# A change to a kernel

A Trainium2 kernel in raw Bass. Each change is traced through the code before it is run; then its result is given, and at the end why.

## The inputs

From the reference program:

~~~python
kernel_name = 'mk_hybrid_d1_jaxref_r8_64bb93'
~~~

The reference program's inputs, by name, type and shape:

~~~text
L0_attn_a_x: float32 [8, 512, 128]
L0_attn_a_Wq: float32 [128, 128]
L0_attn_a_Wk: float32 [128, 128]
L0_attn_a_Wv: float32 [128, 128]
L0_attn_a_Wb: float32 [16, 128]
L0_attn_a_Wo: float32 [128, 128]
L0_attn_a_conv_q: float32 [128, 4]
L0_attn_a_conv_k: float32 [128, 4]
L0_attn_a_conv_v: float32 [128, 4]
L0_attn_a_o_norm_w: float32 [8]
L0_attn_b_Wq: float32 [128, 128]
L0_attn_b_Wk: float32 [128, 128]
L0_attn_b_Wv: float32 [128, 128]
L0_attn_b_Wo: float32 [128, 128]
L0_attn_b_bo: float32 [128]
L0_ffn_Wg: float32 [128, 8]
L0_ffn_W1: float32 [8, 128, 256]
L0_ffn_W2: float32 [8, 256, 128]
~~~

## The kernel

This version passes the check below. Parts that the changes do not touch are left out, as marked.

~~~python
from contextlib import ExitStack
import concourse.bass as bass
from concourse import mybir
F32 = mybir.dt.float32
ALU = mybir.AluOpType
ACT = mybir.ActivationFunctionType
AX_X = mybir.AxisListType.X
B, L, D = 8, 512, 128
H, HD = 16, 8
KC = 4
E, FF = 8, 256
CH = 64
NCH = L // CH
NT = B * CH
J = NT // 128
NB = CH // 2
FC = FF // 128
HV = HD + 1
NP = H // 2
LN_EPS, DELTA_EPS, LIN_EPS = 1e-5, 1e-6, 1e-5
QSCALE = float(HD) ** -0.5
def due(count):
    return not isinstance(count, int) or count > 0
def held(eng, count):
    return count if isinstance(count, int) else eng.snap(eng.to_reg(count))
def bc(ap, axis, n):
    ap = ap.unsqueeze(axis)
    shape = list(ap.shape)
    shape[axis] = n
    return ap.to_broadcast(shape)
def build(nc, d, out):
    with ExitStack() as ctx:
        def sb(name, shape):
            return ctx.enter_context(nc.sbuf_tensor(name, shape, F32))
        def sem(name):
            return ctx.enter_context(nc.semaphore(name))
        ident = sb("ident", [128, 128])
# ... lines 38 to 40 left out
        state_mask = sb("state_mask", [128, H, HV])
        head_mask = sb("head_mask", [128, HD])
        wqkv = sb("wqkv", [128, 3, D])
        conv = sb("conv", [128, 3, KC, D])
        wtap = sb("wtap", [128, 3, KC, D])
        wbeta = sb("wbeta", [128, H])
        wo_a = sb("wo_a", [128, D])
# ... lines 48 to 56 left out
        w2 = sb("w2", [128, E, FC, D])
        eps_ln = sb("eps_ln", [128, 1])
        eps_on = sb("eps_on", [128, 1])
        one_col = sb("one_col", [128, 1])
        x_in = sb("x_in", [128, J, D])
        bn6 = sb("bn6", [128, J, 6])
        mv = sb("mv", [128, J, 2])
# ... lines 64 to 68 left out
        beta_T = sb("beta_T", [H, NT])
        sq = sb("sq", [128, 2, NT])
        rqk = sb("rqk", [128, 2, NT])
        pin = sb("pin", [128, 3, HD, CH])
        beta_p = sb("beta_p", [128, CH])
        q_p = sb("q_p", [128, HD, CH])
        k_p = sb("k_p", [128, HD, CH])
        nkb = sb("nkb", [128, HD, CH])
        prod_mem = sb("prod_mem", [128, CH * HD * HV])
        prod = prod_mem[:].rearrange("p (t m e) -> p t m e", t=CH, m=HD)
        u = sb("u", [128, NB, 2, HD])
        hist_mem = sb("hist_mem", [128, (NB + 1) * HD * HD * 3])
        hist = hist_mem[:].rearrange("p (n m d s) -> p n m d s", n=NB + 1, m=HD, d=HD)
        dots = sb("dots", [128, 2, NB, HD])
        ng = sb("ng", [128, NB])
        nqk = sb("nqk", [128, NB])
        oq_mem = sb("oq_mem", [128, NB * HD * HD])
        oq = oq_mem[:].rearrange("p (n m d) -> p n m d", n=NB, m=HD)
        ofix = sb("ofix", [128, NB, HD])
        o_p = sb("o_p", [128, HD, CH])
        o_T = sb("o_T", [128, NT])
        osq = sb("osq", [128, NT])
# ... lines 91 to 132 left out
        x3 = oq_mem[:, 2 * NT:3 * NT].rearrange("p (j d) -> p j d", j=J)
        bank = ctx.enter_context(nc.psum_tensor("bank", [128, 8, 512], F32))
        TB, QB, KB, MB, XB, ZB, YB = 0, 1, 2, 3, 4, 5, 7
        s_qkv = nc.dram_tensor("s_qkv", [3, B, D, CH], F32, kind="Internal").ap()
        s_beta = nc.dram_tensor("s_beta", [B, H, CH], F32, kind="Internal").ap()
        s_o = nc.dram_tensor("s_o", [B, H, HD, CH], F32, kind="Internal").ap()
        s_x = nc.dram_tensor("s_x", [NCH, 128, J * D], F32, kind="Internal").ap()
        go, w_loaded, taps_ready = sem("go"), sem("w_loaded"), sem("taps_ready")
        pool_ready = sem("pool_ready")
# ... lines 142 to 146 left out
        beta_ready, silu_ready = sem("beta_ready"), sem("silu_ready")
        squared, norms, norm_max = sem("squared"), sem("norms"), sem("norm_max")
        norm_log, norm_ready, qk_ready = sem("norm_log"), sem("norm_ready"), sem("qk_ready")
        qkv_stored, pairs_loaded = sem("qkv_stored"), sem("pairs_loaded")
        pairs_taken, dot_ready = sem("pairs_taken"), sem("dot_ready")
        scal_ready, step, o_part = sem("scal_ready"), sem("step"), sem("o_part")
        o_ready, o_stored, o_loaded = sem("o_ready"), sem("o_stored"), sem("o_loaded")
        o_squared, o_norms, o_log = sem("o_squared"), sem("o_norms"), sem("o_log")
        o_rnorm, on_ready, o_projected = sem("o_rnorm"), sem("on_ready"), sem("o_projected")
        xr_loaded = sem("xr_loaded")
# ... lines 157 to 172 left out
        lin_transposed, linT_ready, lin_projected = sem("lin_transposed"), sem("linT_ready"), sem("lin_projected")
        x3_ready = sem("x3_ready")
        psum_inv = sem("psum_inv")
        WEIGHTS = [(ident, d["ident"]), (wqkv, d["wqkv"]), (conv, d["conv"]), (wbeta, d["wbeta"]),
                   (ones_block, d["ones_block"]), (wo_a, d["wo_a"]), (onorm, d["onorm"]), (wg, d["wg"]),
                   (lower, d["lower"]), (w1, d["w1"]), (w2, d["w2"]), (causal, d["causal"]),
                   (state_mask, d["state_mask"]), (head_mask, d["head_mask"]), (wqk_b, d["wqk_b"]),
                   (wv_b, d["wv_b"]), (wo_b, d["wo_b"]), (bo_row, d["bo_row"])]
        ALL_W = 16 * len(WEIGHTS)
        block = ctx.enter_context(nc.Block())
        @block.sync
        def _(sp):
            def load_x(c):
                taken = held(sp, J * c)
                sp.wait_ge(go, 1)
                if due(taken):
                    sp.wait_ge(xn_ready, taken)
                sp.dma_start(x_in[:].rearrange("p j d -> p (j d)"), d["x"][c]).then_inc(x_loaded, 16)
            def pairs(c):
                one, two, three = held(sp, c + 1), held(sp, 2 * (c + 1)), held(sp, 3 * (c + 1))
                read, stored, taken = held(sp, 16 * 4 * c), held(sp, 16 * 4 * (c + 1)), held(sp, 5 * c)
                sp.wait_ge(go, 1)
                sp.wait_ge(qk_ready, two)
                sp.wait_ge(silu_ready, three)
                sp.wait_ge(beta_ready, one)
                if due(read):
                    sp.wait_ge(pairs_loaded, read)
                for z in range(3):
                    sp.dma_start(s_qkv[z].rearrange("b p t -> p b t"),
                                 qkv[:, z, :].rearrange("p (b t) -> p b t", b=B)).then_inc(qkv_stored, 16)
                sp.dma_start(s_beta.rearrange("b h t -> h b t"),
                             beta_T[:].rearrange("h (b t) -> h b t", b=B)).then_inc(qkv_stored, 16)
                sp.wait_ge(go, 1)
                sp.wait_ge(qkv_stored, stored)
                if due(taken):
                    sp.wait_ge(pairs_taken, taken)
                for z in range(3):
                    sp.dma_start(pin[:, z].rearrange("p d t -> p (d t)"),
                                 s_qkv[z].rearrange("b (h d) t -> (b h) (d t)", h=H)).then_inc(pairs_loaded, 16)
                sp.dma_start(beta_p[:], s_beta.rearrange("b h t -> (b h) t")).then_inc(pairs_loaded, 16)
            def heads_out(c):
                last, this, stored = held(sp, c), held(sp, c + 1), held(sp, 16 * (c + 1))
                sp.wait_ge(go, 1)
                sp.wait_ge(o_ready, this)
                sp.dma_start(s_o.rearrange("b h m t -> (b h) (m t)"),
                             o_p[:].rearrange("p m t -> p (m t)")).then_inc(o_stored, 16)
                sp.wait_ge(go, 1)
                if due(last):
                    sp.wait_ge(x1_ready, last)
                sp.dma_start(x_r[:].rearrange("p j d -> p (j d)"), d["x"][c]).then_inc(xr_loaded, 16)
                sp.wait_ge(go, 1)
                sp.wait_ge(o_stored, stored)
                if due(last):
                    sp.wait_ge(on_ready, last)
                sp.dma_start(o_T[:].rearrange("p (b t) -> p b t", b=B),
                             s_o.rearrange("b h m t -> (h m) b t")).then_inc(o_loaded, 16)
            def store_mid(c):
                this = held(sp, c + 1)
                sp.wait_ge(go, 1)
                sp.wait_ge(x2_ready, this)
                sp.dma_start(s_x[c], x2[:].rearrange("p j d -> p (j d)")).then_inc(x2_stored, 16)
            def load_mid(c):
                last, stored = held(sp, c), held(sp, 16 * (c + 1))
                sp.wait_ge(go, 1)
                sp.wait_ge(x2_stored, stored)
                if due(last):
                    sp.wait_ge(x3_ready, last)
                sp.dma_start(x_b[:].rearrange("p j d -> p (j d)"), s_x[c]).then_inc(xb_loaded, 16)
# ... lines 241 to 246 left out
            for dst, src in WEIGHTS:
                sp.dma_start(dst[:], src).then_inc(w_loaded, 16)
            load_x(1)
            pairs(0)
            load_x(2)
            pairs(1)
            heads_out(0)
            load_x(3)
            pairs(2)
            store_mid(0)
            with sp.Fori(2, NCH - 2) as i:
                heads_out(i - 1)
                load_x(i + 2)
                pairs(i + 1)
                store_mid(i - 1)
            heads_out(NCH - 3)
            pairs(NCH - 1)
            store_mid(NCH - 3)
            heads_out(NCH - 2)
            store_mid(NCH - 2)
            heads_out(NCH - 1)
            store_mid(NCH - 1)
            load_mid(0)
            load_mid(1)
# ... lines 271 to 277 left out
        def _(pool):
            nc.gpsimd.memset(one_col[:], 1.0).then_inc(go, 1)
            nc.gpsimd.memset(xnT[:, :, 0:KC - 1], 0.0).then_inc(pool_ready, 1)
            nc.gpsimd.memset(eps_ln[:], LN_EPS).then_inc(pool_ready, 1)
            nc.gpsimd.memset(eps_on[:], DELTA_EPS).then_inc(pool_ready, 1)
            nc.gpsimd.memset(ones_row[:], 1.0).then_inc(pool_ready, 1)
            nc.gpsimd.memset(state[:].rearrange("p b h e -> p (b h e)"), 0.0).then_inc(pool_ready, 1)
            nc.gpsimd.memset(v_bd[:].rearrange("p b n r e -> p (b n r e)"), 0.0).then_inc(pool_ready, 1)
            pool.wait_ge(pool_ready, 6)
            for par in range(2):
                nc.gpsimd.memset(v_bd[64 * par:64 * par + 64, :, :, par, HD], 1.0).then_inc(pool_ready, 1)
        POOL_ALL = 8
        @block.scalar
        def _(act):
            def prep_rstd(c):
                act.wait_ge(mv_ready, J * (c + 1))
                nc.scalar.activation(rstd[:], mv[:, :, 1], ACT.Ln, bias=eps_ln[:]).then_inc(rstd_log, 1)
                act.wait_ge(rstd_log, c + 1)
                nc.scalar.activation(rstd[:], rstd[:], ACT.Exp, scale=-0.5).then_inc(rstd_ready, 1)
# ... lines 297 to 323 left out
            def prep_square(c):
                act.wait_ge(silu_ready, 3 * c + 2)
                nc.scalar.activation(sq[:], qkv[:, 0:2], ACT.Square).then_inc(squared, 1)
            def prep_norm(c):
                act.wait_ge(norm_max, c + 1)
                nc.scalar.activation(rqk[:], rqk[:], ACT.Ln).then_inc(norm_log, 1)
                act.wait_ge(norm_log, c + 1)
                nc.scalar.activation(rqk[:], rqk[:], ACT.Exp, scale=-0.5).then_inc(norm_ready, 1)
            def out_square(c):
                act.wait_ge(o_loaded, 16 * (c + 1))
                nc.scalar.activation(osq[:], o_T[:], ACT.Square).then_inc(o_squared, 1)
            def out_norm(c):
# ... lines 336 to 374 left out
            def moe_expert(n, e):
                if e + 2 < E:
                    moe_scale(n, e + 2)
                moe_relu(n, e)
                if e + 1 < E:
                    moe_xeT(n, e + 1)
            def moe_end(n):
                act.wait_ge(y_part, E * (n + 1))
                nc.scalar.copy(yT[:], bank[:, YB, :]).then_inc(yT_ready, 1)
            def prep(c, first=False):
                prep_rstd(c)
                prep_xnT(c, first)
                for z in range(3):
                    prep_sigmoid(c, z)
                prep_beta(c)
                prep_square(c)
                prep_norm(c)
            def out_moe(c):
                out_square(c)
                out_norm(c)
                moe_rstd(c)
                moe_xfT(c)
                moe_exp(c)
                moe_start(c)
                for e in range(E):
                    moe_expert(c, e)
                moe_end(c)
            def both(i):
                c, n = i + 1, i - 1
                prep_rstd(c)
                prep_xnT(c)
                out_square(n)
# ... lines 407 to 448 left out
            act.wait_ge(go, 1)
            act.wait_ge(pool_ready, POOL_ALL)
            prep(0, first=True)
            prep(1)
            both(1)
            with act.Fori(2, NCH - 1) as i:
                both(i)
            out_moe(NCH - 2)
            out_moe(NCH - 1)
            def lin_pre(c):
                prep_rstd(NCH + c)
                lin_xT(c)
# ... lines 461 to 501 left out
        def _(pe):
# ... lines 503 to 580 left out
            def moe_expert(n, e):
                moe_up(n, e)
                if e + 1 < E:
                    moe_xe(n, e + 1)
                if e >= 1:
                    moe_down(n, e - 1)
            def moe_end(n):
                moe_down(n, E - 1)
                pe.wait_ge(yT_ready, n + 1)
                for j in range(J):
                    last = nc.tensor.transpose(bank[:, YB, 128 * j:128 * j + 128], yT[:, 128 * j:128 * j + 128], ident[:])
                last.then_inc(y_transposed, 1)
            def prep(c):
                prep_transpose(c)
                for z in range(3):
                    prep_project(c, z)
                prep_beta(c)
                prep_norms(c)
            def out_moe(c):
                out_norms(c)
                out_project(c)
                moe_transpose(c)
                moe_route(c)
                moe_xe(c, 0)
                for e in range(E):
                    moe_expert(c, e)
                moe_end(c)
            def both(i):
                c, n = i + 1, i - 1
                prep_transpose(c)
                out_norms(n)
                prep_project(c, 0)
                out_project(n)
                prep_project(c, 1)
                moe_transpose(n)
                prep_project(c, 2)
                moe_route(n)
                prep_beta(c)
                prep_norms(c)
                moe_xe(n, 0)
                for e in range(E):
                    moe_expert(n, e)
                moe_end(n)
            pe.wait_ge(w_loaded, ALL_W)
            pe.wait_ge(pool_ready, POOL_ALL)
            pe.wait_ge(taps_ready, 2)
            prep(0)
            prep(1)
            both(1)
            with pe.Fori(2, NCH - 1) as i:
                both(i)
            out_moe(NCH - 2)
            out_moe(NCH - 1)
            def lin_project(c):
                pe.wait_ge(xnT_ready, NCH + c + 1)
                if due(3 * c):
# ... lines 637 to 716 left out
            def lin_pre(c):
                prep_transpose(NCH + c)
# ... lines 719 to 775 left out
        def _(dve):
# ... lines 777 to 789 left out
            def prep_stats(c):
                dve.wait_ge(x_loaded, 16 * (c + 1))
                stats(x_in, bn6, mv, bn_done, mv_ready, c)
            def prep_xn(c):
                dve.wait_ge(rstd_ready, c + 1)
                if due(c):
                    dve.wait_ge(xn_transposed, c)
                normed(xn, x_in, mv, rstd, xn_ready)
            def prep_silu(c, z):
                dve.wait_ge(sig_ready, 3 * c + z + 1)
                if z == 0:
                    if due(16 * 4 * c):
                        dve.wait_ge(qkv_stored, 16 * 4 * c)
                tt(qkv[:, z], bank[:, (QB, KB, QB)[z], :], sig[:, z], ALU.mult).then_inc(silu_ready, 1)
            def prep_norm_max(c):
                dve.wait_ge(norms, c + 1)
                ts(rqk[:], bank[:, QB:QB + 2, :], DELTA_EPS ** 2, None, ALU.max).then_inc(norm_max, 1)
            def prep_qk(c):
                dve.wait_ge(norm_ready, c + 1)
                stt(qkv[:, 0], qkv[:, 0], QSCALE, rqk[:, 0], ALU.mult, ALU.mult).then_inc(qk_ready, 1)
                tt(qkv[:, 1], qkv[:, 1], rqk[:, 1], ALU.mult).then_inc(qk_ready, 1)
            def delta_pre(c, first=False):
                dve.wait_ge(pairs_loaded, 16 * 4 * (c + 1))
                nc.vector.tensor_copy(q_p[:], pin[:, 0]).then_inc(pairs_taken, 1)
                nc.vector.tensor_copy(k_p[:], pin[:, 1]).then_inc(pairs_taken, 1)
                stt(nkb[:], pin[:, 1], -1.0, bc(beta_p[:], 1, HD), ALU.mult, ALU.mult).then_inc(pairs_taken, 1)
                tt(prod[:, :, :, HD].rearrange("p t m -> p m t"), pin[:, 2], bc(beta_p[:], 1, HD), ALU.mult
                   ).then_inc(pairs_taken, 1)
                if first:
                    nc.vector.memset(hist[:, 0, :, :, 2], 0.0).then_inc(pairs_taken, 1)
                else:
                    nc.vector.tensor_copy(hist[:, 0, :, :, 2], hist[:, NB, :, :, 2]).then_inc(pairs_taken, 1)
                dve.wait_ge(pairs_taken, 5 * c + 3)
                tt(dots[:, 0], nkb[:, :, 1::2].rearrange("p d n -> p n d"), k_p[:, :, 0::2].rearrange("p d n -> p n d"),
                   ALU.mult).then_inc(dot_ready, 1)
                tt(dots[:, 1], q_p[:, :, 0::2].rearrange("p d n -> p n d"), k_p[:, :, 1::2].rearrange("p d n -> p n d"),
                   ALU.mult).then_inc(dot_ready, 1)
                dve.wait_ge(dot_ready, 2 * c + 1)
                red(ng[:], dots[:, 0], AX_X, ALU.add).then_inc(scal_ready, 1)
                dve.wait_ge(dot_ready, 2 * c + 2)
                red(nqk[:], dots[:, 1], AX_X, ALU.add, negate=True).then_inc(scal_ready, 1)
                dve.wait_ge(pairs_taken, 5 * (c + 1))
                dve.wait_ge(scal_ready, 2 * (c + 1))
            def delta_block(c, n):
                at = 5 * (NB * c + n)
                s_in = hist[:, n, :, :, 2]
                if n:
                    if due(at):
                        dve.wait_ge(step, at)
                t = slice(2 * n, 2 * n + 2)
                tt(prod[:, t, :, 0:HD], bc(s_in, 1, 2), bc(nkb[:, :, t].rearrange("p d t -> p t d"), 2, HD), ALU.mult
                   ).then_inc(step, 1)
                dve.wait_ge(step, at + 1)
                red(u[:, n], prod[:, t], AX_X, ALU.add).then_inc(step, 1)
                dve.wait_ge(step, at + 2)
                stt(u[:, n, 1], u[:, n, 0], ng[:, n:n + 1], u[:, n, 1], ALU.mult, ALU.add).then_inc(step, 1)
                dve.wait_ge(step, at + 3)
                tt(hist[:, n, :, :, 0:2].rearrange("p m d s -> p s m d"), bc(u[:, n], 3, HD),
                   bc(k_p[:, :, t].rearrange("p d t -> p t d"), 2, HD), ALU.mult).then_inc(step, 1)
                dve.wait_ge(step, at + 4)
                red(hist[:, n + 1, :, :, 2], hist[:, n], AX_X, ALU.add).then_inc(step, 1)
            def delta_out(c):
                dve.wait_ge(step, 5 * NB * (c + 1))
                if due(16 * c):
                    dve.wait_ge(o_stored, 16 * c)
                for s in range(2):
                    if s:
                        dve.wait_ge(o_part, 5 * c + 3)
                    tt(oq, hist[:, 1:, :, :, 2], bc(q_p[:, :, s::2].rearrange("p d n -> p n d"), 2, HD), ALU.mult
                       ).then_inc(o_part, 1)
                    if s == 0:
                        tt(ofix[:], u[:, :, 1], bc(nqk[:], 2, HD), ALU.mult).then_inc(o_part, 1)
                    dve.wait_ge(o_part, 5 * c + (1, 4)[s])
                    red(o_p[:, :, s::2].rearrange("p m n -> p n m"), oq, AX_X, ALU.add).then_inc(o_part, 1)
                dve.wait_ge(o_part, 5 * (c + 1))
                o0 = o_p[:, :, 0::2].rearrange("p m n -> p n m")
                tt(o0, o0, ofix[:], ALU.add).then_inc(o_ready, 1)
            def out_on(c):
                dve.wait_ge(o_rnorm, c + 1)
                tt(on[:], o_T[:], orn[:], ALU.mult).then_inc(on_ready, 1)
            def out_residual(c):
                dve.wait_ge(o_projected, c + 1)
                dve.wait_ge(xr_loaded, 16 * (c + 1))
                tt(x1[:], x_r[:], bank[:, MB, :].rearrange("p (j d) -> p j d", j=J), ALU.add).then_inc(x1_ready, 1)
                dve.wait_ge(x1_ready, c + 1)
                stats(x1, bn6f, mvf, bnf_done, mvf_ready, c)
            def moe_xn(n, src):
                dve.wait_ge(rstdf_ready, n + 1)
                if due(E * n):
                    dve.wait_ge(xe_ready, E * n)
                normed(xf, src, mvf, rstdf, xf_ready)
# ... lines 881 to 908 left out
            def moe_residual(n, stored):
                dve.wait_ge(y_transposed, n + 1)
                if due(stored):
                    dve.wait_ge(x2_stored, stored)
                tt(x2[:], x1[:], bank[:, YB, :].rearrange("p (j d) -> p j d", j=J), ALU.add).then_inc(x2_ready, 1)
            dve.wait_ge(w_loaded, ALL_W)
            tt(wtap[:], bc(wqkv[:], 2, KC), conv[:], ALU.mult).then_inc(taps_ready, 1)
            ts(wo_n[:], wo_a[:], onorm[:], None, ALU.mult).then_inc(taps_ready, 1)
            dve.wait_ge(pool_ready, POOL_ALL)
            def prep_all(c):
                prep_stats(c)
                prep_xn(c)
                for z in range(3):
                    prep_silu(c, z)
                prep_norm_max(c)
                prep_qk(c)
            def step1(i, prep=True, moe=True, first=False):
                c, n = i + 1, i - 1
                delta_pre(i, first)
                for blk in range(NB):
                    delta_block(i, blk)
                    if prep:
                        if blk == 0:
                            prep_stats(c)
                        elif blk == 1:
                            prep_xn(c)
                        elif blk in (5, 7, 10):
                            prep_silu(c, (5, 7, 10).index(blk))
                        elif blk == 13:
                            prep_norm_max(c)
                        elif blk == 15:
                            prep_qk(c)
                    if moe:
                        if blk == 4:
                            out_on(n)
                        elif blk == 6:
                            out_residual(n)
                        elif blk == 8:
                            moe_xn(n, x1)
                        elif blk == 11:
                            moe_rank(n)
                        elif blk == 12:
                            moe_gate(n)
                delta_out(i)
                if moe:
                    moe_residual(n, 16 * n)
            prep_all(0)
            step1(0, moe=False, first=True)
            step1(1)
            with dve.Fori(2, NCH - 1) as i:
                step1(i)
            step1(NCH - 1, prep=False)
            n = NCH - 1
            out_on(n)
            out_residual(n)
            moe_xn(n, x1)
            moe_rank(n)
            moe_gate(n)
            moe_residual(n, 16 * n)
            def lin_pre(c):
                dve.wait_ge(xb_loaded, 16 * (c + 1))
                stats(x_b, bn6, mv, bn_done, mv_ready, NCH + c)
# ... lines 971 to 1063 left out
def kernel(**inputs):
# ... lines 1065 to 1075 left out
    arrays = {
# ... lines 1077 to 1081 left out
        "onorm": np.tile(a("attn_a_o_norm_w"), H)[:, None],
# ... lines 1083 to 1098 left out
    d = {k: nc.dram_tensor("in_" + k, v.shape, mybir.dt.from_np(v.dtype), kind="ExternalInput").ap()
         for k, v in arrays.items()}
    out = nc.dram_tensor("out_x", (NCH, 128, J * D), F32, kind="ExternalOutput").ap()
# ... lines 1102 to 1106 left out
~~~

## The check

Each version is built for the chip and then run in the instruction-level simulator with its race detector on. The run must end, and the outputs must be finite and agree with the reference within bounds. A version can fail by a data race, a semaphore race, a deadlock, NaN or inf, wrong values, a read of memory that it has not written, or a refusal by the build. The simulator fills memory that was never written with NaN and refuses most reads of bytes that still belong to an earlier tile.

## Change 1, to the kernel above

~~~diff
--- before.py
+++ after.py
@@ -13,7 +13,10 @@
 NCH = L // CH
 NT = B * CH
 J = NT // 128
-NB = CH // 2
+BS = 4
+NB = CH // BS
+O_GROUPS = ((0, 8), (8, 13), (13, 16))
+PAIRS = BS * (BS - 1) // 2
 FC = FF // 128
 HV = HD + 1
 NP = H // 2
@@ -41,7 +44,6 @@
         state_mask = sb("state_mask", [128, H, HV])
         head_mask = sb("head_mask", [128, HD])
         wqkv = sb("wqkv", [128, 3, D])
-        conv = sb("conv", [128, 3, KC, D])
         wtap = sb("wtap", [128, 3, KC, D])
         wbeta = sb("wbeta", [128, H])
         wo_a = sb("wo_a", [128, D])
@@ -57,6 +59,8 @@
         w2 = sb("w2", [128, E, FC, D])
         eps_ln = sb("eps_ln", [128, 1])
         eps_on = sb("eps_on", [128, 1])
+        eps_l2 = sb("eps_l2", [128, 1])
+        neg_l2 = sb("neg_l2", [128, 1])
         one_col = sb("one_col", [128, 1])
         x_in = sb("x_in", [128, J, D])
         bn6 = sb("bn6", [128, J, 6])
@@ -69,22 +73,22 @@
         beta_T = sb("beta_T", [H, NT])
         sq = sb("sq", [128, 2, NT])
         rqk = sb("rqk", [128, 2, NT])
-        pin = sb("pin", [128, 3, HD, CH])
+        pin = sb("pin", [128, 2, HD, CH])
         beta_p = sb("beta_p", [128, CH])
         q_p = sb("q_p", [128, HD, CH])
         k_p = sb("k_p", [128, HD, CH])
-        nkb = sb("nkb", [128, HD, CH])
+        wv = sb("wv", [128, 2 * HD, CH])
+        kk = sb("kk", [128, HD, PAIRS, NB])
+        wv_part = sb("wv_part", [128, 2 * HD, BS - 1, NB])
+        nw = sb("nw", [128, HD, CH])
         prod_mem = sb("prod_mem", [128, CH * HD * HV])
         prod = prod_mem[:].rearrange("p (t m e) -> p t m e", t=CH, m=HD)
-        u = sb("u", [128, NB, 2, HD])
-        hist_mem = sb("hist_mem", [128, (NB + 1) * HD * HD * 3])
+        u = sb("u", [128, NB, BS, HD])
+        hist_mem = sb("hist_mem", [128, (NB + 1) * HD * HD * (BS + 1)])
         hist = hist_mem[:].rearrange("p (n m d s) -> p n m d s", n=NB + 1, m=HD, d=HD)
-        dots = sb("dots", [128, 2, NB, HD])
-        ng = sb("ng", [128, NB])
-        nqk = sb("nqk", [128, NB])
-        oq_mem = sb("oq_mem", [128, NB * HD * HD])
-        oq = oq_mem[:].rearrange("p (n m d) -> p n m d", n=NB, m=HD)
-        ofix = sb("ofix", [128, NB, HD])
+        qk = sb("qk", [128, HD, BS, NB])
+        oq_mem = sb("oq_mem", [128, 8 * BS * HD * HD])
+        ofix = sb("ofix", [128, BS, NB, HD])
         o_p = sb("o_p", [128, HD, CH])
         o_T = sb("o_T", [128, NT])
         osq = sb("osq", [128, NT])
@@ -133,8 +137,8 @@
         x3 = oq_mem[:, 2 * NT:3 * NT].rearrange("p (j d) -> p j d", j=J)
         bank = ctx.enter_context(nc.psum_tensor("bank", [128, 8, 512], F32))
         TB, QB, KB, MB, XB, ZB, YB = 0, 1, 2, 3, 4, 5, 7
-        s_qkv = nc.dram_tensor("s_qkv", [3, B, D, CH], F32, kind="Internal").ap()
-        s_beta = nc.dram_tensor("s_beta", [B, H, CH], F32, kind="Internal").ap()
+        s_qkv = nc.dram_tensor("s_qkv", [NCH, 3, B, D, CH], F32, kind="Internal").ap()
+        s_beta = nc.dram_tensor("s_beta", [NCH, B, H, CH], F32, kind="Internal").ap()
         s_o = nc.dram_tensor("s_o", [B, H, HD, CH], F32, kind="Internal").ap()
         s_x = nc.dram_tensor("s_x", [NCH, 128, J * D], F32, kind="Internal").ap()
         go, w_loaded, taps_ready = sem("go"), sem("w_loaded"), sem("taps_ready")
@@ -147,10 +151,9 @@
         beta_ready, silu_ready = sem("beta_ready"), sem("silu_ready")
         squared, norms, norm_max = sem("squared"), sem("norms"), sem("norm_max")
         norm_log, norm_ready, qk_ready = sem("norm_log"), sem("norm_ready"), sem("qk_ready")
-        qkv_stored, pairs_loaded = sem("qkv_stored"), sem("pairs_loaded")
-        pairs_taken, dot_ready = sem("pairs_taken"), sem("dot_ready")
-        scal_ready, step, o_part = sem("scal_ready"), sem("step"), sem("o_part")
-        o_ready, o_stored, o_loaded = sem("o_ready"), sem("o_stored"), sem("o_loaded")
+        qkv_stored, kv_loaded, q_loaded = sem("qkv_stored"), sem("kv_loaded"), sem("q_loaded")
+        pre, taken, step, o_part = sem("pre"), sem("taken"), sem("step"), sem("o_part")
+        o_stored, o_loaded = sem("o_stored"), sem("o_loaded")
         o_squared, o_norms, o_log = sem("o_squared"), sem("o_norms"), sem("o_log")
         o_rnorm, on_ready, o_projected = sem("o_rnorm"), sem("on_ready"), sem("o_projected")
         xr_loaded = sem("xr_loaded")
@@ -173,12 +176,17 @@
         lin_transposed, linT_ready, lin_projected = sem("lin_transposed"), sem("linT_ready"), sem("lin_projected")
         x3_ready = sem("x3_ready")
         psum_inv = sem("psum_inv")
-        WEIGHTS = [(ident, d["ident"]), (wqkv, d["wqkv"]), (conv, d["conv"]), (wbeta, d["wbeta"]),
+        WEIGHTS = [(ident, d["ident"]), (wqkv, d["wqkv"]), (wtap, d["conv"]), (wbeta, d["wbeta"]),
                    (ones_block, d["ones_block"]), (wo_a, d["wo_a"]), (onorm, d["onorm"]), (wg, d["wg"]),
                    (lower, d["lower"]), (w1, d["w1"]), (w2, d["w2"]), (causal, d["causal"]),
                    (state_mask, d["state_mask"]), (head_mask, d["head_mask"]), (wqk_b, d["wqk_b"]),
                    (wv_b, d["wv_b"]), (wo_b, d["wo_b"]), (bo_row, d["bo_row"])]
         ALL_W = 16 * len(WEIGHTS)
+        POOL_ALL = 10
+        TAKES = 4
+        FIRST = [i * (BS - 1) - i * (i - 1) // 2 for i in range(BS)]
+        PRE_OPS = 2 + (BS - 1) + 3 + 2 * (BS - 1)
+        OUT_OPS = 3 + 3 + 13 * len(O_GROUPS)
         block = ctx.enter_context(nc.Block())
         @block.sync
         def _(sp):
@@ -188,32 +196,39 @@
                 if due(taken):
                     sp.wait_ge(xn_ready, taken)
                 sp.dma_start(x_in[:].rearrange("p j d -> p (j d)"), d["x"][c]).then_inc(x_loaded, 16)
-            def pairs(c):
+            def pairs_out(c):
                 one, two, three = held(sp, c + 1), held(sp, 2 * (c + 1)), held(sp, 3 * (c + 1))
-                read, stored, taken = held(sp, 16 * 4 * c), held(sp, 16 * 4 * (c + 1)), held(sp, 5 * c)
                 sp.wait_ge(go, 1)
                 sp.wait_ge(qk_ready, two)
                 sp.wait_ge(silu_ready, three)
                 sp.wait_ge(beta_ready, one)
-                if due(read):
-                    sp.wait_ge(pairs_loaded, read)
                 for z in range(3):
-                    sp.dma_start(s_qkv[z].rearrange("b p t -> p b t"),
+                    sp.dma_start(s_qkv[c, z].rearrange("b p t -> p b t"),
                                  qkv[:, z, :].rearrange("p (b t) -> p b t", b=B)).then_inc(qkv_stored, 16)
-                sp.dma_start(s_beta.rearrange("b h t -> h b t"),
+                sp.dma_start(s_beta[c].rearrange("b h t -> h b t"),
                              beta_T[:].rearrange("h (b t) -> h b t", b=B)).then_inc(qkv_stored, 16)
+            def pairs_in(c):
+                stored, last = held(sp, 16 * 4 * (c + 1)), held(sp, TAKES * c)
                 sp.wait_ge(go, 1)
                 sp.wait_ge(qkv_stored, stored)
-                if due(taken):
-                    sp.wait_ge(pairs_taken, taken)
-                for z in range(3):
+                if due(last):
+                    sp.wait_ge(taken, last)
+                for z in range(2):
                     sp.dma_start(pin[:, z].rearrange("p d t -> p (d t)"),
-                                 s_qkv[z].rearrange("b (h d) t -> (b h) (d t)", h=H)).then_inc(pairs_loaded, 16)
-                sp.dma_start(beta_p[:], s_beta.rearrange("b h t -> (b h) t")).then_inc(pairs_loaded, 16)
+                                 s_qkv[c, z + 1].rearrange("b (h d) t -> (b h) (d t)", h=H)).then_inc(kv_loaded, 16)
+                sp.dma_start(beta_p[:], s_beta[c].rearrange("b h t -> (b h) t")).then_inc(kv_loaded, 16)
+            def q_in(c):
+                last, stored = held(sp, OUT_OPS * c), held(sp, 16 * 4 * (c + 1))
+                sp.wait_ge(go, 1)
+                sp.wait_ge(qkv_stored, stored)
+                if due(last):
+                    sp.wait_ge(o_part, last)
+                sp.dma_start(q_p[:].rearrange("p d t -> p (d t)"),
+                             s_qkv[c, 0].rearrange("b (h d) t -> (b h) (d t)", h=H)).then_inc(q_loaded, 16)
             def heads_out(c):
-                last, this, stored = held(sp, c), held(sp, c + 1), held(sp, 16 * (c + 1))
+                last, this, stored = held(sp, c), held(sp, OUT_OPS * (c + 1)), held(sp, 16 * (c + 1))
                 sp.wait_ge(go, 1)
-                sp.wait_ge(o_ready, this)
+                sp.wait_ge(o_part, this)
                 sp.dma_start(s_o.rearrange("b h m t -> (b h) (m t)"),
                              o_p[:].rearrange("p m t -> p (m t)")).then_inc(o_stored, 16)
                 sp.wait_ge(go, 1)
@@ -247,24 +262,40 @@
             for dst, src in WEIGHTS:
                 sp.dma_start(dst[:], src).then_inc(w_loaded, 16)
             load_x(1)
-            pairs(0)
+            pairs_out(0)
+            pairs_in(0)
             load_x(2)
-            pairs(1)
+            pairs_out(1)
+            pairs_in(1)
+            q_in(0)
+            load_x(3)
+            pairs_out(2)
+            pairs_in(2)
             heads_out(0)
-            load_x(3)
-            pairs(2)
-            store_mid(0)
-            with sp.Fori(2, NCH - 2) as i:
+            q_in(1)
+            load_x(4)
+            pairs_out(3)
+            with sp.Fori(2, NCH - 3) as i:
+                pairs_in(i + 1)
                 heads_out(i - 1)
-                load_x(i + 2)
-                pairs(i + 1)
-                store_mid(i - 1)
+                q_in(i)
+                load_x(i + 3)
+                store_mid(i - 2)
+                pairs_out(i + 2)
+            pairs_in(NCH - 2)
+            heads_out(NCH - 4)
+            q_in(NCH - 3)
+            store_mid(NCH - 5)
+            pairs_out(NCH - 1)
+            pairs_in(NCH - 1)
             heads_out(NCH - 3)
-            pairs(NCH - 1)
+            q_in(NCH - 2)
+            store_mid(NCH - 4)
+            heads_out(NCH - 2)
+            q_in(NCH - 1)
             store_mid(NCH - 3)
-            heads_out(NCH - 2)
+            heads_out(NCH - 1)
             store_mid(NCH - 2)
-            heads_out(NCH - 1)
             store_mid(NCH - 1)
             load_mid(0)
             load_mid(1)
@@ -280,13 +311,95 @@
             nc.gpsimd.memset(xnT[:, :, 0:KC - 1], 0.0).then_inc(pool_ready, 1)
             nc.gpsimd.memset(eps_ln[:], LN_EPS).then_inc(pool_ready, 1)
             nc.gpsimd.memset(eps_on[:], DELTA_EPS).then_inc(pool_ready, 1)
+            nc.gpsimd.memset(eps_l2[:], DELTA_EPS ** 2).then_inc(pool_ready, 1)
+            nc.gpsimd.memset(neg_l2[:], -DELTA_EPS ** 2).then_inc(pool_ready, 1)
             nc.gpsimd.memset(ones_row[:], 1.0).then_inc(pool_ready, 1)
             nc.gpsimd.memset(state[:].rearrange("p b h e -> p (b h e)"), 0.0).then_inc(pool_ready, 1)
             nc.gpsimd.memset(v_bd[:].rearrange("p b n r e -> p (b n r e)"), 0.0).then_inc(pool_ready, 1)
-            pool.wait_ge(pool_ready, 6)
+            pool.wait_ge(pool_ready, 8)
             for par in range(2):
                 nc.gpsimd.memset(v_bd[64 * par:64 * par + 64, :, :, par, HD], 1.0).then_inc(pool_ready, 1)
-        POOL_ALL = 8
+            tt = nc.gpsimd.tensor_tensor
+            def delta_pre(c):
+                base = PRE_OPS * c
+                keys, values = wv[:, 0:HD], wv[:, HD:2 * HD]
+                by_step = wv[:].rearrange("p f (n j) -> p f j n", j=BS)
+                k_step = pin[:, 0].rearrange("p d (n j) -> p d j n", j=BS)
+                pool.wait_ge(kv_loaded, 16 * 3 * (c + 1))
+                if due(c):
+                    pool.wait_ge(taken, TAKES * c)
+                tt(keys, pin[:, 0], bc(beta_p[:], 1, HD), ALU.mult).then_inc(pre, 1)
+                tt(values, pin[:, 1], bc(beta_p[:], 1, HD), ALU.mult).then_inc(pre, 1)
+                pool.wait_ge(pre, base + 1)
+                for i in range(BS - 1):
+                    tt(kk[:, :, FIRST[i]:FIRST[i + 1]], by_step[:, 0:HD, i + 1:], bc(k_step[:, :, i], 2, BS - 1 - i), ALU.mult
+                       ).then_inc(pre, 1)
+                for k in range(3):
+                    pool.wait_ge(pre, base + 2 + BS - 1 + k)
+                    half = HD >> (k + 1)
+                    tt(kk[:, 0:half], kk[:, 0:half], kk[:, half:2 * half], ALU.add).then_inc(pre, 1)
+                for i in range(BS - 1):
+                    part = wv_part[:, :, 0:BS - 1 - i]
+                    pool.wait_ge(pre, base + 2 + BS + 2 + 2 * i)
+                    tt(part, bc(by_step[:, :, i], 2, BS - 1 - i), bc(kk[:, 0, FIRST[i]:FIRST[i + 1]], 1, 2 * HD), ALU.mult
+                       ).then_inc(pre, 1)
+                    pool.wait_ge(pre, base + 2 + BS + 3 + 2 * i)
+                    tt(by_step[:, :, i + 1:], by_step[:, :, i + 1:], part, ALU.subtract).then_inc(pre, 1)
+            def delta_out(c):
+                base = OUT_OPS * c
+                q_step = q_p[:].rearrange("p d (n j) -> p d j n", j=BS)
+                k_step = k_p[:].rearrange("p d (n j) -> p d j n", j=BS)
+                o_step = o_p[:].rearrange("p m (n j) -> p m n j", j=BS)
+                pool.wait_ge(q_loaded, 16 * (c + 1))
+                pool.wait_ge(taken, TAKES * (c + 1))
+                tt(qk[:, :, 0], q_step[:, :, 0], k_step[:, :, 0], ALU.mult).then_inc(o_part, 1)
+                tt(qk[:, :, 1:3], bc(q_step[:, :, 1], 2, 2), k_step[:, :, 2:4], ALU.mult).then_inc(o_part, 1)
+                tt(qk[:, :, 3], q_step[:, :, 2], k_step[:, :, 3], ALU.mult).then_inc(o_part, 1)
+                for k in range(3):
+                    pool.wait_ge(o_part, base + 3 + k)
+                    half = HD >> (k + 1)
+                    tt(qk[:, 0:half], qk[:, 0:half], qk[:, half:2 * half], ALU.add).then_inc(o_part, 1)
+                if due(c):
+                    pool.wait_ge(o_stored, 16 * c)
+                for g, (first, end) in enumerate(O_GROUPS):
+                    at, n = base + 6 + 13 * g, slice(first, end)
+                    oq = oq_mem[:, 0:(end - first) * BS * HD * HD].rearrange("p (n j m d) -> p n j m d", j=BS, m=HD, d=HD)
+                    flat = oq_mem[:, 0:(end - first) * BS * HD * HD].rearrange("p (x d) -> p x d", d=HD)
+                    pool.wait_ge(step, BS * (NB * c + end))
+                    pool.wait_ge(o_part, at - 3 if g else at)
+                    for j in range(BS):
+                        s_at = hist[:, first + (j > 0):end + (j > 0), :, :, BS]
+                        tt(oq[:, :, j], s_at, bc(q_step[:, :, j, n].rearrange("p d n -> p n d"), 2, HD), ALU.mult
+                           ).then_inc(o_part, 1)
+                    fix = ofix[:, :, n]
+                    tt(fix[:, 0], u[:, n, 0], bc(qk[:, 0, 0, n], 2, HD), ALU.mult).then_inc(o_part, 1)
+                    tt(fix[:, 1:3], u[:, n, 2:4].rearrange("p n j m -> p j n m"), bc(qk[:, 0, 1:3, n], 3, HD), ALU.mult
+                       ).then_inc(o_part, 1)
+                    tt(fix[:, 3], u[:, n, 3], bc(qk[:, 0, 3, n], 2, HD), ALU.mult).then_inc(o_part, 1)
+                    pool.wait_ge(o_part, at + 4)
+                    tt(flat[:, :, 0:4], flat[:, :, 0:4], flat[:, :, 4:8], ALU.add).then_inc(o_part, 1)
+                    pool.wait_ge(o_part, at + 8)
+                    tt(flat[:, :, 0:2], flat[:, :, 0:2], flat[:, :, 2:4], ALU.add).then_inc(o_part, 1)
+                    pool.wait_ge(o_part, at + 9)
+                    tt(o_p[:, :, BS * first:BS * end].rearrange("p m t -> p t m"),
+                       flat[:, :, 0].rearrange("p (t m) -> p t m", m=HD), flat[:, :, 1].rearrange("p (t m) -> p t m", m=HD),
+                       ALU.add).then_inc(o_part, 1)
+                    pool.wait_ge(o_part, at + 10)
+                    tt(o_step[:, :, n, 0], o_step[:, :, n, 0], fix[:, 0].rearrange("p n m -> p m n"), ALU.add
+                       ).then_inc(o_part, 1)
+                    tt(o_step[:, :, n, 1:3].rearrange("p m n j -> p j m n"),
+                       o_step[:, :, n, 1:3].rearrange("p m n j -> p j m n"), fix[:, 1::2].rearrange("p j n m -> p j m n"),
+                       ALU.subtract).then_inc(o_part, 1)
+                    pool.wait_ge(o_part, at + 12)
+                    last = tt(o_step[:, :, n, 1], o_step[:, :, n, 1], fix[:, 2].rearrange("p n m -> p m n"), ALU.subtract)
+                    last.then_inc(o_part, 1)
+            delta_pre(0)
+            delta_pre(1)
+            delta_out(0)
+            with pool.Fori(1, NCH - 1) as i:
+                delta_pre(i + 1)
+                delta_out(i)
+            delta_out(NCH - 1)
         @block.scalar
         def _(act):
             def prep_rstd(c):
@@ -325,8 +438,10 @@
                 act.wait_ge(silu_ready, 3 * c + 2)
                 nc.scalar.activation(sq[:], qkv[:, 0:2], ACT.Square).then_inc(squared, 1)
             def prep_norm(c):
+                act.wait_ge(norms, c + 1)
+                nc.scalar.activation(rqk[:], bank[:, QB:QB + 2, :], ACT.Relu, bias=neg_l2[:]).then_inc(norm_max, 1)
                 act.wait_ge(norm_max, c + 1)
-                nc.scalar.activation(rqk[:], rqk[:], ACT.Ln).then_inc(norm_log, 1)
+                nc.scalar.activation(rqk[:], rqk[:], ACT.Ln, bias=eps_l2[:]).then_inc(norm_log, 1)
                 act.wait_ge(norm_log, c + 1)
                 nc.scalar.activation(rqk[:], rqk[:], ACT.Exp, scale=-0.5).then_inc(norm_ready, 1)
             def out_square(c):
@@ -400,7 +515,7 @@
                     moe_expert(c, e)
                 moe_end(c)
             def both(i):
-                c, n = i + 1, i - 1
+                c, n = i + 2, i - 1
                 prep_rstd(c)
                 prep_xnT(c)
                 out_square(n)
@@ -450,11 +565,12 @@
             act.wait_ge(pool_ready, POOL_ALL)
             prep(0, first=True)
             prep(1)
+            prep(2)
             both(1)
-            with act.Fori(2, NCH - 1) as i:
+            with act.Fori(2, NCH - 2) as i:
                 both(i)
-            out_moe(NCH - 2)
-            out_moe(NCH - 1)
+            for c in range(NCH - 3, NCH):
+                out_moe(c)
             def lin_pre(c):
                 prep_rstd(NCH + c)
                 lin_xT(c)
@@ -606,7 +722,7 @@
                     moe_expert(c, e)
                 moe_end(c)
             def both(i):
-                c, n = i + 1, i - 1
+                c, n = i + 2, i - 1
                 prep_transpose(c)
                 out_norms(n)
                 prep_project(c, 0)
@@ -626,11 +742,12 @@
             pe.wait_ge(taps_ready, 2)
             prep(0)
             prep(1)
+            prep(2)
             both(1)
-            with pe.Fori(2, NCH - 1) as i:
+            with pe.Fori(2, NCH - 2) as i:
                 both(i)
-            out_moe(NCH - 2)
-            out_moe(NCH - 1)
+            for c in range(NCH - 3, NCH):
+                out_moe(c)
             def lin_project(c):
                 pe.wait_ge(xnT_ready, NCH + c + 1)
                 if due(3 * c):
@@ -801,69 +918,41 @@
                     if due(16 * 4 * c):
                         dve.wait_ge(qkv_stored, 16 * 4 * c)
                 tt(qkv[:, z], bank[:, (QB, KB, QB)[z], :], sig[:, z], ALU.mult).then_inc(silu_ready, 1)
-            def prep_norm_max(c):
-                dve.wait_ge(norms, c + 1)
-                ts(rqk[:], bank[:, QB:QB + 2, :], DELTA_EPS ** 2, None, ALU.max).then_inc(norm_max, 1)
             def prep_qk(c):
                 dve.wait_ge(norm_ready, c + 1)
                 stt(qkv[:, 0], qkv[:, 0], QSCALE, rqk[:, 0], ALU.mult, ALU.mult).then_inc(qk_ready, 1)
                 tt(qkv[:, 1], qkv[:, 1], rqk[:, 1], ALU.mult).then_inc(qk_ready, 1)
-            def delta_pre(c, first=False):
-                dve.wait_ge(pairs_loaded, 16 * 4 * (c + 1))
-                nc.vector.tensor_copy(q_p[:], pin[:, 0]).then_inc(pairs_taken, 1)
-                nc.vector.tensor_copy(k_p[:], pin[:, 1]).then_inc(pairs_taken, 1)
-                stt(nkb[:], pin[:, 1], -1.0, bc(beta_p[:], 1, HD), ALU.mult, ALU.mult).then_inc(pairs_taken, 1)
-                tt(prod[:, :, :, HD].rearrange("p t m -> p m t"), pin[:, 2], bc(beta_p[:], 1, HD), ALU.mult
-                   ).then_inc(pairs_taken, 1)
+            def delta_take(c, first=False):
+                dve.wait_ge(pre, PRE_OPS * (c + 1))
+                if not first:
+                    dve.wait_ge(step, 4 * NB * c)
+                nc.vector.tensor_copy(prod[:, :, :, HD].rearrange("p t m -> p m t"), wv[:, HD:2 * HD]).then_inc(taken, 1)
+                ts(nw[:], wv[:, 0:HD], -1.0, None, ALU.mult).then_inc(taken, 1)
                 if first:
-                    nc.vector.memset(hist[:, 0, :, :, 2], 0.0).then_inc(pairs_taken, 1)
+                    nc.vector.memset(hist[:, 0, :, :, BS], 0.0).then_inc(taken, 1)
                 else:
-                    nc.vector.tensor_copy(hist[:, 0, :, :, 2], hist[:, NB, :, :, 2]).then_inc(pairs_taken, 1)
-                dve.wait_ge(pairs_taken, 5 * c + 3)
-                tt(dots[:, 0], nkb[:, :, 1::2].rearrange("p d n -> p n d"), k_p[:, :, 0::2].rearrange("p d n -> p n d"),
-                   ALU.mult).then_inc(dot_ready, 1)
-                tt(dots[:, 1], q_p[:, :, 0::2].rearrange("p d n -> p n d"), k_p[:, :, 1::2].rearrange("p d n -> p n d"),
-                   ALU.mult).then_inc(dot_ready, 1)
-                dve.wait_ge(dot_ready, 2 * c + 1)
-                red(ng[:], dots[:, 0], AX_X, ALU.add).then_inc(scal_ready, 1)
-                dve.wait_ge(dot_ready, 2 * c + 2)
-                red(nqk[:], dots[:, 1], AX_X, ALU.add, negate=True).then_inc(scal_ready, 1)
-                dve.wait_ge(pairs_taken, 5 * (c + 1))
-                dve.wait_ge(scal_ready, 2 * (c + 1))
-            def delta_block(c, n):
-                at = 5 * (NB * c + n)
-                s_in = hist[:, n, :, :, 2]
+                    dve.wait_ge(o_part, OUT_OPS * (c - 1) + 6 + 13)
+                    nc.vector.tensor_copy(hist[:, 0, :, :, BS], hist[:, NB, :, :, BS]).then_inc(taken, 1)
+                nc.vector.tensor_copy(k_p[:], pin[:, 0]).then_inc(taken, 1)
+                dve.wait_ge(taken, TAKES * (c + 1))
+            def delta_block(c, n, first=False):
+                at = 4 * (NB * c + n)
+                s_in = hist[:, n, :, :, BS]
+                t = slice(BS * n, BS * n + BS)
+                for g, (begin, _) in enumerate(O_GROUPS):
+                    if g and n == begin - 1 and not first:
+                        dve.wait_ge(o_part, OUT_OPS * (c - 1) + 6 + 13 * (g + 1))
                 if n:
-                    if due(at):
-                        dve.wait_ge(step, at)
-                t = slice(2 * n, 2 * n + 2)
-                tt(prod[:, t, :, 0:HD], bc(s_in, 1, 2), bc(nkb[:, :, t].rearrange("p d t -> p t d"), 2, HD), ALU.mult
+                    dve.wait_ge(step, at)
+                tt(prod[:, t, :, 0:HD], bc(s_in, 1, BS), bc(nw[:, :, t].rearrange("p d t -> p t d"), 2, HD), ALU.mult
                    ).then_inc(step, 1)
                 dve.wait_ge(step, at + 1)
                 red(u[:, n], prod[:, t], AX_X, ALU.add).then_inc(step, 1)
                 dve.wait_ge(step, at + 2)
-                stt(u[:, n, 1], u[:, n, 0], ng[:, n:n + 1], u[:, n, 1], ALU.mult, ALU.add).then_inc(step, 1)
+                tt(hist[:, n, :, :, 0:BS].rearrange("p m d s -> p s m d"), bc(u[:, n], 3, HD),
+                   bc(k_p[:, :, t].rearrange("p d t -> p t d"), 2, HD), ALU.mult).then_inc(step, 1)
                 dve.wait_ge(step, at + 3)
-                tt(hist[:, n, :, :, 0:2].rearrange("p m d s -> p s m d"), bc(u[:, n], 3, HD),
-                   bc(k_p[:, :, t].rearrange("p d t -> p t d"), 2, HD), ALU.mult).then_inc(step, 1)
-                dve.wait_ge(step, at + 4)
-                red(hist[:, n + 1, :, :, 2], hist[:, n], AX_X, ALU.add).then_inc(step, 1)
-            def delta_out(c):
-                dve.wait_ge(step, 5 * NB * (c + 1))
-                if due(16 * c):
-                    dve.wait_ge(o_stored, 16 * c)
-                for s in range(2):
-                    if s:
-                        dve.wait_ge(o_part, 5 * c + 3)
-                    tt(oq, hist[:, 1:, :, :, 2], bc(q_p[:, :, s::2].rearrange("p d n -> p n d"), 2, HD), ALU.mult
-                       ).then_inc(o_part, 1)
-                    if s == 0:
-                        tt(ofix[:], u[:, :, 1], bc(nqk[:], 2, HD), ALU.mult).then_inc(o_part, 1)
-                    dve.wait_ge(o_part, 5 * c + (1, 4)[s])
-                    red(o_p[:, :, s::2].rearrange("p m n -> p n m"), oq, AX_X, ALU.add).then_inc(o_part, 1)
-                dve.wait_ge(o_part, 5 * (c + 1))
-                o0 = o_p[:, :, 0::2].rearrange("p m n -> p n m")
-                tt(o0, o0, ofix[:], ALU.add).then_inc(o_ready, 1)
+                red(hist[:, n + 1, :, :, BS], hist[:, n], AX_X, ALU.add).then_inc(step, 1)
             def out_on(c):
                 dve.wait_ge(o_rnorm, c + 1)
                 tt(on[:], o_T[:], orn[:], ALU.mult).then_inc(on_ready, 1)
@@ -912,7 +1001,7 @@
                     dve.wait_ge(x2_stored, stored)
                 tt(x2[:], x1[:], bank[:, YB, :].rearrange("p (j d) -> p j d", j=J), ALU.add).then_inc(x2_ready, 1)
             dve.wait_ge(w_loaded, ALL_W)
-            tt(wtap[:], bc(wqkv[:], 2, KC), conv[:], ALU.mult).then_inc(taps_ready, 1)
+            tt(wtap[:], bc(wqkv[:], 2, KC), wtap[:], ALU.mult).then_inc(taps_ready, 1)
             ts(wo_n[:], wo_a[:], onorm[:], None, ALU.mult).then_inc(taps_ready, 1)
             dve.wait_ge(pool_ready, POOL_ALL)
             def prep_all(c):
@@ -920,45 +1009,44 @@
                 prep_xn(c)
                 for z in range(3):
                     prep_silu(c, z)
-                prep_norm_max(c)
                 prep_qk(c)
-            def step1(i, prep=True, moe=True, first=False):
-                c, n = i + 1, i - 1
-                delta_pre(i, first)
+            def step1(i, prep=True, moe=True, residual=True, first=False):
+                c, n = i + 2, i - 1
+                delta_take(i, first)
                 for blk in range(NB):
-                    delta_block(i, blk)
+                    delta_block(i, blk, first)
                     if prep:
                         if blk == 0:
                             prep_stats(c)
                         elif blk == 1:
                             prep_xn(c)
-                        elif blk in (5, 7, 10):
-                            prep_silu(c, (5, 7, 10).index(blk))
-                        elif blk == 13:
-                            prep_norm_max(c)
-                        elif blk == 15:
+                        elif blk in (6, 8, 10):
+                            prep_silu(c, (6, 8, 10).index(blk))
+                        elif blk == 14:
                             prep_qk(c)
+                    if residual and blk == 3:
+                        moe_residual(n - 1, 16 * (n - 1))
                     if moe:
-                        if blk == 4:
+                        if blk == 5:
                             out_on(n)
-                        elif blk == 6:
+                        elif blk == 7:
                             out_residual(n)
-                        elif blk == 8:
+                        elif blk == 9:
                             moe_xn(n, x1)
                         elif blk == 11:
                             moe_rank(n)
                         elif blk == 12:
                             moe_gate(n)
-                delta_out(i)
-                if moe:
-                    moe_residual(n, 16 * n)
             prep_all(0)
-            step1(0, moe=False, first=True)
-            step1(1)
-            with dve.Fori(2, NCH - 1) as i:
+            prep_all(1)
+            step1(0, moe=False, residual=False, first=True)
+            step1(1, residual=False)
+            with dve.Fori(2, NCH - 2) as i:
                 step1(i)
+            step1(NCH - 2, prep=False)
             step1(NCH - 1, prep=False)
             n = NCH - 1
+            moe_residual(n - 1, 16 * (n - 1))
             out_on(n)
             out_residual(n)
             moe_xn(n, x1)
~~~

### Trace

1. The hunks in order:
 - Constants: `BS = 4`, `NB` goes 32 to 16, and `O_GROUPS` and `PAIRS` (6) are new.
 - Buffers: `conv`, `nkb`, `dots`, `ng`, `nqk` go. `eps_l2`, `neg_l2`, `wv`, `kk`, `wv_part`, `nw`, `qk` come. `pin`, `u`, `hist_mem`, `ofix` are reshaped.
 - DRAM: `s_qkv` and `s_beta` gain a chunk index.
 - Semaphores: `kv_loaded`, `q_loaded`, `pre`, `taken` replace five others. `o_ready` becomes a count of `o_part`.
 - Weights: `conv` is loaded into `wtap`, then multiplied in place.
 - SP: `pairs` is split into `pairs_out`, `pairs_in`, `q_in`, and reordered.
 - Pool: two more memsets, `delta_pre`, `delta_out`.
 - ACT: `prep_norm` takes the max as Relu, and `both` uses `c = i + 2`. PE also uses `c = i + 2`.
 - DVE: `delta_take`, a four-operation `delta_block`, `moe_residual` one step later, and prep two chunks ahead.

2. Space per partition. Removed bytes: conv 6144, hist 3584, pin 2048, nkb 2048, dots 2048, ng and nqk 256, in all 16128. Added: kk 3072, wv 4096, wv_part 3072, nw 2048, qk 2048, ofix 1024, two columns 8, in all 15368. The total shrinks. `oq_mem` remains 8192 bytes, so `x3` still fits. Other views in lines 91 to 132 are left out.

3. Startup. The first Pool group on `pool_ready` is xnT, eps_ln, eps_on, eps_l2, neg_l2, ones_row, state, v_bd = 8, matching `wait_ge(pool_ready, 8)`. Two more make 10 = `POOL_ALL`. ACT waits for 10 before either new bias is read. `wtap` is among the 18 loads, and DVE waits `ALL_W` before its in-place multiply at identical addresses.

4. Counts in `delta_pre`. `PRE_OPS = 2 + 3 + 3 + 6 = 14`; `FIRST = [0, 3, 5, 6]`.
 - Keys and values give base+2, and the three kk products give base+5.
 - The folds wait 5, 6, 7 and end at 8. The first part waits 8, its subtract waits 9, then 10, 11, 12, 13, ending at 14.
 - The Trainium skill's GPSIMD page warns that consecutive Pool instructions are no barrier between cores. Every dependent operation here has its wait.
 - For i=0 the shapes are `by_step[:, :, 1:]` [128,16,3,16] and kk broadcast [128,16,3,16]. They agree, with three free dimensions.

5. Is the algebra right? kk holds beta_j k_j·k_i from unmodified keys. Step i subtracts kk times w_i from every later j, and w_i is final by then. This is forward substitution for keys and values alike. `u` = values minus W·S follows from `nw` and slot HD of `prod`. The state reduction sums four outer products and slot BS. The state is correct.

6. Output algebra. `s_at` is the state before the block for j=0 and after it for j>0.
 - o0 adds u0(q0·k0).
 - o1 subtracts u2(q1·k2) and u3(q1·k3), which are fix 1 and fix 2. o2 subtracts u3(q2·k3), fix 3. o3 needs nothing.
 - `fix[:, 1::2]` picks 1 and 3 for steps 1 and 2, and the last subtract uses fix 2. All four are right.

7. Counts in `delta_out`. `OUT_OPS = 6 + 39 = 45`. In a group: four products to at+4, three fixes to at+7, folds at+8 and at+9, o_p at+10, corrections at+11 and at+12, last at+13. Waits are at+4, 8, 9, 10, 12. The next group reuses `oq_mem` after `at - 3`, its predecessor's at+10, when both folds and the read into `o_p` have ended. `pool.wait_ge(step, BS * (NB * c + end))` matches four increments a block; for c=1, end=13 it is 116, when `hist[13]` is written.

8. Can DVE overwrite what Pool still reads? `delta_take(c)` waits `45(c-1) + 19`, group 0 of the last chunk, before writing `hist[0]` slot BS and `k_p`. Block 7 writes `hist[8]` after 45(c-1)+32. Block 12 writes `hist[13]` after 45(c-1)+45. Group 1 reads from hist[8] and u[8], group 2 from hist[13] and u[13], so each is covered. While Pool reads slot BS, DVE writes slots 0 to 3 of `hist[8]`: interleaved but different bytes.

9. Is `wv` or `pin` replaced early? `delta_pre(c)` waits `taken` 4c; `pairs_in(c)` waits the same. `taken` 4c follows `pre` 14c, so Pool's reads of `pin` and `beta_p` are over. `q_in(c)` waits `o_part` 45c, past the last q use.

10. The `s_o` scratch lost its DVE order. Chunk c's store waits `o_part` 45(c+1), whose group 2 waits step 64(c+1). DVE reaches that after `out_on(c-1)` at block 5, which waited for a result of `o_loaded`. The previous read from `s_o` has therefore landed.

11. SP trips. `pairs_in` runs 0,1,2, then 3,4,5 in the loop, then 6,7. `q_in` runs 0,1, loop 2,3,4, then 5,6,7. `load_x` ends at 7 on i=4. `heads_out` and `store_mid` each cover 0 to 7. `q_in(0)` waits 64 after `pairs_in(1)` waited 128; in the loop `q_in(i)` follows a wait of 64(i+2). No partial DMA count from a later transfer can satisfy a needed wait. The same holds for `kv_loaded`, since the next three loads follow `taken`.

12. Deadlock, start: `pairs_in(2)` needs taken 8, so `delta_take(1)`, so group 0 of Pool output 0, so `q_in(0)`, issued earlier. Middle, i=2: `heads_out(1)` precedes DVE's need at step 2 block 5. `store_mid(0)` needs residual 0 at block 3, and `pairs_out(4)` needs block 14. End: `q_in(6)` precedes `heads_out(6)`; `q_in(7)` follows output 6 and precedes output 7. No cycle forms in printed code.

13. DVE, ACT and PE prep covers 0 to 7, with loop c=4..7. MoE covers 0 to 7 too. `moe_residual` runs n-1=0 at step 2, 5 at step 7, then 6 and 7. It reads x1 at block 3 before `out_residual` at block 7. At i=2 its `x2_stored` threshold is 0, harmless because x2 has not been stored. The YB read precedes `moe_gate(n)`; exact PE waits there are left out.

14. Does ACT's Relu overwrite `rqk` during `prep_qk(c-1)`? `prep_square(c)` waits `silu_ready` 3c+2. That silu follows DVE's `qkv_stored` 64c, which required `qk_ready` 2c. The read is complete. Relu(x-e)+e equals max(x,e), and ACT may read PSUM. PE's later writes to QB and KB wait in `prep_project`, left out; `norm_max` retains its count.

15. Pool operands are all SBUF. SP's loop holds 12 values against 11 and has more dynamic DRAM addresses; whether registers suffice is not shown. The riskiest new access is Pool's read of `hist` and `u` beside DVE's next chunk, closed by `dve.wait_ge(o_part, OUT_OPS * (c - 1) + 6 + 13 * (g + 1))`. No fault was established, so a pass is forecast, with left-out aliases and bank waits as the remaining risk.

Verdict before the run: it passes the check (chance of passing: 80 in 100).

### Result

The version passed the check.

## Why change 1 passed

A near version failed with a data race:

~~~text
RaceCondition: Single-core race (core 0)
READ(qk) without proper synchronization with prior op WRITE(qk) which is Pool instruction #50, but this READ is only synchronized with Pool instructions through #49.
Prior Instruction I-499 :  PL TensorTensor wait:S[o_part]>=5 out=[dt.float32@qk_set:[[512, 128], [1, 64]]] in=[dt.float32@qk_set:[[512, 128], [1, 64]], dt.float32@qk_set+64:[[512, 128], [1, 64]]] op=AluOpType.add  update:S[o_part]++1
Current Instruction I-505 :  PL TensorTensor out=[dt.float32@ofix_set:[[512, 128], [1, 64]]] in=[dt.float32@u_set:[[512, 128], [32, 8], [1, 8]], dt.float32@qk_set:[[512, 128], [1, 8], [0, 8]]] op=AluOpType.mult  update:S[o_part]++1
~~~

From that version to this one:

~~~diff
--- before.py
+++ after.py
@@ -367,6 +367,5 @@
                     flat = oq_mem[:, 0:(end - first) * BS * HD * HD].rearrange("p (x d) -> p x d", d=HD)
                     pool.wait_ge(step, BS * (NB * c + end))
-                    if g:
-                        pool.wait_ge(o_part, at - 6)
+                    pool.wait_ge(o_part, at - 3 if g else at)
                     for j in range(BS):
                         s_at = hist[:, first + (j > 0):end + (j > 0), :, :, BS]
@@ -926,4 +925,6 @@
             def delta_take(c, first=False):
                 dve.wait_ge(pre, PRE_OPS * (c + 1))
+                if not first:
+                    dve.wait_ge(step, 4 * NB * c)
                 nc.vector.tensor_copy(prod[:, :, :, HD].rearrange("p t m -> p m t"), wv[:, HD:2 * HD]).then_inc(taken, 1)
                 ts(nw[:], wv[:, 0:HD], -1.0, None, ALU.mult).then_inc(taken, 1)
~~~

The place is the join between the `qk` folds and the first output group. The folds in `delta_out` take `o_part` from base+3 to base+6. The third waits base+5 and makes base+6. The `ofix` products then read `qk[:, 0, ...]`. Group 0 has `at = base + 6`, and `pool.wait_ge(o_part, at - 3 if g else at)` waits exactly that count.

The near version waited only `if g`. Its message fits chunk 0: I-499, the add with `wait:S[o_part]>=5`, is the third fold, Pool instruction #50. I-505 is the product of `u` and `qk` into `ofix`, synchronized only through #49. The rule is that an earlier Pool write needs a covering wait or an explicit drain before a read of the same bytes, even on its own queue.

The Trainium skill warns of stale reads when a different core wrote the partitions. Both operands here cover 128 partitions, so each core reads its own. It does not say that a core's write has landed before its next read, so harm on a chip is unclear, not run.

For later groups `at - 3` adds nothing: the earlier wait for `at + 12` already passed it.

The other differing line, `dve.wait_ge(step, 4 * NB * c)`, orders the last write of `hist[:, NB]` before the copies in `delta_take`. The last read of `prod` was already covered by the last block's own wait for `at + 2`. Group 0 of the previous output covers only eight blocks. Its removal alone was not run.

The trace in hindsight. Steps 7 and 8 carried the forecast, but only in part. Step 7 lists the waits inside a group and `at - 3` for later groups, and omits group 0's wait for base+6, the one that protects `qk`. Step 8 cites 45(c-1)+19 for `delta_take` and omits the `step` wait of 64c beside it, on which the copy of `hist[:, NB]` rests. Recounts of 14, 45, 116 and the 12 held values agree. Steps 10, 12, 13 and 14 lean on left-out ACT or PE lines; the pass settles their doubts, and the register doubt of step 15, for build and simulator only.

To carry over. When arithmetic moves to the Pool queue with a semaphore count per operation, check each loop's first trip for a wait covering the last write before the loop, since waits under `if g` leave that trip open.
